# A change to a kernel

A Trainium2 kernel in raw Bass. Each change is traced through the code before it is run; then its result is given, and at the end why.

## The inputs

From the reference program:

~~~python
kernel_name = 'mk_recurrent_d2_jaxref_r4_d6d27f'
~~~

The reference program's inputs, by name, type and shape:

~~~text
L0_attn_x: float32 [4, 1024, 256]
L0_attn_proj_mat: float32 [16, 128]
L0_attn_wq: float32 [256, 256]
L0_attn_bq: float32 [256]
L0_attn_wk: float32 [256, 256]
L0_attn_bk: float32 [256]
L0_attn_wv: float32 [256, 256]
L0_attn_bv: float32 [256]
L0_attn_wo: float32 [256, 256]
L0_attn_bo: float32 [256]
L0_attn_ln1_g: float32 [256]
L0_attn_ln1_b: float32 [256]
L0_attn_w1: float32 [256, 1024]
L0_attn_b1: float32 [1024]
L0_attn_w2: float32 [1024, 256]
L0_attn_b2: float32 [256]
L0_attn_ln2_g: float32 [256]
L0_attn_ln2_b: float32 [256]
L0_ffn_W_r: float32 [256, 256]
L0_ffn_W_k: float32 [256, 256]
L0_ffn_W_v: float32 [256, 256]
L0_ffn_mu_r: float32 [256]
L0_ffn_mu_k: float32 [256]
L1_attn_W_in: float32 [1024, 256]
L1_attn_conv_w: float32 [512, 4]
L1_attn_conv_b: float32 [512]
L1_attn_W_xproj: float32 [48, 512]
L1_attn_W_dt: float32 [512, 16]
L1_attn_b_dt: float32 [512]
L1_attn_A_log: float32 [512, 16]
L1_attn_D_skip: float32 [512]
L1_attn_W_out: float32 [256, 512]
L1_ffn_gate_W: float32 [256, 8]
L1_ffn_gate_b: float32 [8]
L1_ffn_W1: float32 [8, 256, 512]
L1_ffn_b1: float32 [8, 512]
L1_ffn_W2: float32 [8, 512, 256]
L1_ffn_b2: float32 [8, 256]
L1_ffn_ln_gamma: float32 [256]
L1_ffn_ln_beta: float32 [256]
~~~

## The kernel

This version passes the check below. Parts that the changes do not touch are left out, as marked.

~~~python
import numpy as np
from contextlib import ExitStack
import concourse.bass as bass
from concourse import mybir
F32 = mybir.dt.float32
BF16 = mybir.dt.bfloat16
I32 = mybir.dt.int32
ALU = mybir.AluOpType
ACT = mybir.ActivationFunctionType
AX = mybir.AxisListType
B, L, D = 4, 1024, 256
P = 128
TB = L // P
NT = B * TB
KD = D // P
CH = 512
NC_ = L // CH
EPS = 1e-5
H, DH, M = 16, 16, 128
# ... lines 20 to 24 left out
E, HE = 8, 512
# ... lines 26 to 56 left out
def phase_a(nc, g):
    at, use, taken = {}, {}, [0, 0, 0]
    for i, job in enumerate(SEQ):
        at[job] = i
# ... lines 61 to 63 left out
    with ctx:
        def sb(name, shape, dt=F32):
            return ctx.enter_context(nc.sbuf_tensor(name, shape, dt))
        def sem(name):
            return ctx.enter_context(nc.semaphore(name))
# ... lines 69 to 80 left out
        ident = sb("ident_a", [P, P])
# ... lines 82 to 128 left out
        h_ok = sem("h_ok"); mix_ok = sem("mix_ok"); part_ok = sem("mix_parts"); th_ok = sem("th_ok")
# ... lines 130 to 165 left out
        with nc.Block() as block:
# ... lines 167 to 241 left out
            def _(pool):
# ... lines 243 to 263 left out
                def mixture(b, i):
                    dst = (xr, xk)[i]
# ... lines 266 to 320 left out
            def _(dv):
                v_ = nc.vector
                def prepare():
# ... lines 324 to 328 left out
                    src = prj
                    for i in range(3):
                        v_.tensor_copy(prs[:, i, :], src[:, :]).then_inc(proj_split, 1)
                        if i < 2:
# ... lines 333 to 335 left out
                            src = prl
# ... lines 337 to 355 left out
                def batch(b, last):
                    n = [2 * LN_LINKS]
                    def link(k):
                        n[0] += k
                        dv.wait_ge(dve, b * DVE_LINKS + n[0])
# ... lines 361 to 559 left out
            def _(pe):
                mm = nc.tensor.matmul
# ... lines 562 to 633 left out
                def batch(b, last):
                    def key_turns(s):
# ... lines 636 to 641 left out
                        for tt in range(2):
                            for hd in range(4):
                                i, e = divmod(hd, 2)
                                t = 2 * tp + tt
                                at = i * CH + tt * 2 * M + e * M
# ... lines 647 to 751 left out
DI, NS, DC, DR = 512, 16, 4, 16
KI = DI // P
STEPS = KI * NS
NBB, NCB, NH, NU = 3, 4, 3, KI + 1
FIRST = ([("conv", m, c) for m in range(KI) for c in range(NC_)]
         + [("bc", 0, c) for c in range(NC_)] + [("dt", 0, c) for c in range(NC_)])
FILL = {
# ... lines 759 to 772 left out
    (3, 4): ("bc", 0, 0, 0), (3, 5): ("bc", 0, 0, 1), (3, 6): ("bc", 0, 1, 0), (3, 7): ("bc", 0, 1, 1),
    (3, 8): ("dt", 0, 0, 0), (3, 9): ("dt", 0, 1, 0), (3, 11): ("z", 3, 0, 0), (3, 12): ("z", 3, 1, 0),
}
FILL0 = {
# ... lines 777 to 783 stand in the diff
def batch_of(b, kind, m):
    if kind == "out":
        return b - 1
    return b if kind == "dt" and m else b + 1
# ... lines 788 to 793 stand in the diff
            return batch_of(b, kind, k), kind, k, c, piece
    return None
def half_jobs():
    at = {}
    for kind, m, c in FIRST:
        at[0, kind, m, c] = len(at)
# ... lines 800 to 804 left out
    for c in range(4):
        at[B - 1, "out", 0, c] = len(at)
    return at
DRIVE = (8, 10, 12, 12)
# ... lines 809 to 816 stand in the diff
        def sb(name, shape, dt=F32):
            return ctx.enter_context(nc.sbuf_tensor(name, shape, dt))
        def sem(name):
            return ctx.enter_context(nc.semaphore(name))
        early = g["early"]
        rows = g["rows"]
        xi4 = rows[:, 0:KI * (DC - 1 + L)].rearrange("p (m t) -> p m t", m=KI)
        late = sb("late", [P, 10 * L])
        def part(of, at, shape, dt=F32):
            n = int(np.prod(shape))
            v = of[:, at:at + n]
            v = v if dt is F32 else v.bitcast(dt)
            if len(shape) == 2:
                return v.rearrange("p (a b) -> p a b", b=shape[1])
            if len(shape) == 3:
                return v.rearrange("p (a b c) -> p a b c", b=shape[1], c=shape[2])
            return v
# ... lines 834 to 841 left out
        pr = part(late, 3 * L, [NH, L])
        dB = part(late, 6 * L, [2, L])
        dt = part(late, 8 * L, [2, L])
        w_bc, w_dt, acol, taps, vecs, one, ident = (g[n] for n in ("w_bc", "w_dt", "acol", "taps", "vecs", "one", "ident_m"))
# ... lines 846 to 853 stand in the diff
        so = sb("m_so", [P, TB, D])
        pos = sb("pos", [P, 2, NT], I32)
        ent = sb("ent", [P, 2, NT, 4], I32)
        texp = sb("texp", [P, 2, NTILE], I32)
# ... lines 858 to 868 stand in the diff
            taken[0] += int(np.prod(shape))
            assert taken[0] <= 8 * L
            return part(late, at, shape, dt)
        eidx_i = table([NT, E], I32); eidx = table([NT, E]); jidx_i = table([NTILE, E], I32); jidx = table([NTILE, E])
        keep = table([E, NT]); one8 = table([E]); m8 = table([NT]); ex = table([NT, E])
        srt = table([NT, 8]); srti = table([NT, 8], mybir.dt.uint32); idf = table([NT, 2])
        oh = table([NT, E]); tot = table([E, NT]); inc = table([E, NT]); a8 = table([NT, E]); cnt = table([4, E])
# ... lines 876 to 891 stand in the diff
        pT1, pM1, pM2, pT2 = Q
        dA, du, _, Y = (q[:, :, :].rearrange("p a b -> p (a b)") for q in Q)
        X = [Q[2][:, i, :] for i in range(2)]
        R0, R1 = Q[3][:, 0, :], Q[3][:, 1, :]
        w_ok, in_ok, x_in = (g[n] for n in ("m_w_in", "m_in_ok", "m_x_in"))
        wo_in = sem("m_wo_in"); skip_ok = sem("m_skip_ok"); dus_ok = sem("m_dus_ok"); prep = sem("m_prep"); diag_ok = sem("m_diag"); a_ok = sem("m_a_ok")
        bc_st = sem("m_bc_stored"); stored = sem("m_stored")
        b_in = [sem(f"m_b_in{i}") for i in range(NBB)]
        c_in = [sem(f"m_c_in{i}") for i in range(NCB)]
        x_full = sem("m_x_full"); x_read = sem("m_x_read")
        sig_ok = sem("m_sig_ok"); silu_ok = sem("m_silu_ok"); soft_ok = sem("m_soft_ok"); dt_ok = sem("m_dt_ok"); du_ok = sem("m_du_ok")
# ... lines 903 to 911 stand in the diff
        ln = sem("e_ln"); fn = sem("e_fn"); sl = sem("e_silu"); fin = sem("e_fin"); og_out = [sem(f"e_og_out{i}") for i in range(NF)]; f_out = sem("e_out")
        def tile_at(b, kind, m):
            return b * NQT + (TILES if b else TILES0).index((kind, m))
        half = lambda ap, c: ap[:, c * CH:(c + 1) * CH]
        turns_of = [len(range(i, NTILE, NR)) for i in range(NR)]
        one_hot_at = []
        with nc.Block() as block:
            @block.sync
# ... lines 920 to 926 stand in the diff
                sp.wait_ge(pads, 1)
# ... lines 928 to 936 stand in the diff
                    sp.wait_ge(bc_st, 16 * (b + 1))
                def next_input(b):
                    sp.wait_ge(x_full, AT[b - 1, "z", 3, 1] + 1)
                    sp.dma_start(xT[:, :, :], g["xn1T_s"][b]).then_inc(x_in, 16)
                def store_out(b):
                    sp.wait_ge(x_read, AT[b, "out", 0, 3] + 1)
                    sp.dma_start(g["mx_s"][b * L:(b + 1) * L, 0:D].rearrange("(t p) d -> p t d", p=P), so[:, :, :]).then_inc(stored, 16)
                def rows_in(b, i):
                    n = b * STEPS + i
                    row = lambda j: g["bc_s"][b, j:j + 1, :].to_broadcast([P, L])
                    if n >= NBB:
                        sp.wait_ge(dB_ok, n - NBB + 1)
                    sp.dma_start(bb[:, n % NBB, :], row(i % NS)).then_inc(b_in[n % NBB], 16)
# ... lines 950 to 955 stand in the diff
                        rows_in(b, i)
# ... lines 957 to 960 left out
                        if i == 8 and b == B - 1:
                            sp.wait_ge(sc, 64 * 16)
# ... lines 963 to 989 stand in the diff
                nc.gpsimd.memset(xi[:, :, 0:DC - 1], 0.0).then_inc(prep, 1)
                nc.gpsimd.memset(dr[:, :], 1.0).then_inc(prep, 1)
                nc.gpsimd.memset(ipad[:, :, :], 0).then_inc(cst, 1)
                pool.wait_ge(cst, 1)
# ... lines 994 to 1007 stand in the diff
                def silu(b, kind, m):
                    q = tile_at(b, kind, m)
                    dst = (u if kind == "conv" else zs)[:, (b * KI + m) % NU, :]
                    pool.wait_ge(sig_ok, 3 * q + 3)
                    nc.gpsimd.tensor_tensor(dst, dst, sig[:, q % 2, :], ALU.mult).then_inc(silu_ok, 1)
                def rate(t):
                    pool.wait_ge(soft_ok, 2 * t + 2)
                    nc.gpsimd.tensor_tensor(dt[:, t % 2, :], dt[:, t % 2, :], soft[:, :], ALU.add).then_inc(dt_ok, 1)
                def drive(t):
                    pool.wait_ge(dt_ok, t + 1)
                    pool.wait_ge(silu_ok, tile_at(t // KI, "conv", t % KI) + 1)
                    pool.wait_ge(du_ok, t)
                    nc.gpsimd.tensor_tensor(dus[:, :], dt[:, t % 2, :], u[:, t % NU, :], ALU.mult).then_inc(dus_ok, 1)
                def times_c(b, i):
                    n = b * STEPS + i
                    pool.wait_ge(c_in[n % NCB], 16 * (n // NCB) + 16)
                    if n >= NH:
                        pool.wait_ge(y_full, n - NH + 1)
                    pool.wait_ge(h_ok, n + 1)
                    nc.gpsimd.tensor_tensor(pr[:, n % NH, :], h[:, n % NH, :], cb[:, n % NCB, :], ALU.mult).then_inc(pr_ok, 1)
# ... lines 1028 to 1065 left out
                pool.wait_ge(pads, 33)
                def enter(i):
# ... lines 1068 to 1073 stand in the diff
                        if b in (1, 2) and i % 2:
                            enter(((b - 1) * STEPS + i) // 2)
                        besides(b, i // NS, i % NS)
# ... lines 1077 to 1091 stand in the diff
                pool.wait_ge(stored, 16 * B)
                def second_rows(n):
# ... lines 1094 to 1112 stand in the diff
            def _(ac):
                A = nc.scalar.activation
# ... lines 1115 to 1124 left out
                def evacuate(b, kind, m, c):
                    at = AT[b, kind, m, c]
                    t = b * KI + m
                    ac.wait_ge(x_full, at + 1)
                    src = X[at % 2]
                    if kind == "x":
                        if m >= 2 or b:
                            ac.wait_ge(x_full, AT[b - (m < 2), "conv", (m - 2) % KI, 1] + 1)
                        A(xi[:, m % 2, DC - 1 + c * CH:DC - 1 + (c + 1) * CH], src[:, :], ACT.Identity).then_inc(x_read, 1)
                    elif kind == "conv":
                        if t >= NU:
                            ac.wait_ge(skip_ok, t - NU + 1)
                            driven(t - NU)
                        A(half(u[:, t % NU, :], c), src[:, :], ACT.Identity, bias=vecs[:, 0, m:m + 1]).then_inc(x_read, 1)
                    elif kind == "z":
                        if t >= NU:
                            ac.wait_ge(yg_ok, t - NU + 1)
                        A(half(zs[:, t % NU, :], c), src[:, :], ACT.Identity).then_inc(x_read, 1)
                    elif kind == "bc":
                        if b:
                            ac.wait_ge(bc_st, 16 * b)
                        A(half(dr[0:DR, :], c), src[2 * NS:2 * NS + DR, :], ACT.Identity)
                        A(half(bc[:, :], c), src[0:2 * NS, :], ACT.Identity).then_inc(x_read, 1)
                    elif kind == "dt":
                        if t:
                            ac.wait_ge(dt_ok, t)
                        if t >= 2:
                            driven(t - 2)
                            ac.wait_ge(dA_ok, (t - 1) * NS)
                        A(half(dt[:, t % 2, :], c), src[:, :], ACT.Relu)
                        A(half(soft[:, :], c), src[:, :], ACT.Abs).then_inc(x_read, 1)
                    else:
                        if b:
                            ac.wait_ge(stored, 16 * b)
                        A(so[:, 2 * c:2 * c + 2, :].rearrange("p t d -> p (t d)"), src[:, :], ACT.Identity).then_inc(x_read, 1)
# ... lines 1160 to 1318 left out
                for b in range(B):
                    for i in range(STEPS):
# ... lines 1321 to 1329 left out
                            block1(b, s)
                        elif m == 2:
# ... lines 1332 to 1342 stand in the diff
                    if q >= 2:
                        ac.wait_ge(m1, q - 1)
                    A(xsT[:, q % 2, :], pT1[:, q % 2, 0:KD * P], ACT.Identity).then_inc(t1c, 1)
# ... lines 1346 to 1351 left out
                def hidden_turned(r, n):
                    q = r * NTILE + n
                    ac.wait_ge(t2, q + 1)
                    if q >= 2:
                        ac.wait_ge(m2, q - 1)
# ... lines 1357 to 1361 left out
                def silu(n):
                    ac.wait_ge(fn, n + 1)
                    A(f[:, n % NF, :], f[:, n % NF, :], ACT.Silu).then_inc(sl, 1)
                for r in range(2):
# ... lines 1366 to 1368 left out
                    for n in range(NTILE):
                        hidden_turned(r, n)
                        if n + 1 < NTILE:
# ... lines 1372 to 1380 stand in the diff
                v_ = nc.vector
                lg = g["lg"]
                v_.tensor_reduce(m8, lg[:, :, :], AX.X, ALU.max).then_inc(rt, 1)
                dv.wait_ge(rt, 1)
                v_.tensor_tensor(ex, lg[:, :, :], m8.unsqueeze(2).to_broadcast([P, NT, E]), ALU.subtract).then_inc(rt, 1)
                dv.wait_ge(rt, 2)
                dv.wait_ge(w_ok, 16 * g["loads"])
                for m in range(KI):
                    for k in range(DC):
                        v_.tensor_scalar(tapd[:, m, k, :], ident[:, :], taps[:, m, k:k + 1], None, ALU.mult).then_inc(diag_ok, 1)
                dv.wait_ge(a_ok, 1)
                v_.tensor_scalar(acol[:, :, :], acol[:, :, :], -1.0, None, ALU.mult).then_inc(a_ok, 1)
# ... lines 1393 to 1399 left out
                def route():
# ... lines 1401 to 1408 left out
                    for t in range(NT):
                        v_.max_index(srti[:, t, :], srt[:, t, :], ex[:, t, :]).then_inc(rt, 1)
# ... lines 1411 to 1417 stand in the diff
                        step(v_.tensor_copy(ent[:, r, :, 3].bitcast(F32), srt[:, :, r]))
                        if r:
# ... lines 1420 to 1437 left out
                        step(v_.tensor_tensor(jge, jidx, over_t(cnt[:, 1, :], NTILE), ALU.is_ge))
                        step(v_.tensor_reduce(jf, jge, AX.X, ALU.add))
# ... lines 1440 to 1454 stand in the diff
                    dv.wait_ge(du_ok, t + 1)
                    if n >= 2:
                        dv.wait_ge(h_ok, n - 1)
                    v_.tensor_tensor(dB[:, n % 2, :], du[:, :], bb[:, n % NBB, :], ALU.mult).then_inc(dB_ok, 1)
                def scan(n):
                    dv.wait_ge(dA_ok, n + 1)
                    dv.wait_ge(dB_ok, n + 1)
                    if n >= NH:
                        dv.wait_ge(pr_ok, n - NH + 1)
                    v_.tensor_tensor_scan(h[:, n % NH, :], dA[:, :], dB[:, n % 2, :], 0.0, ALU.mult, ALU.add).then_inc(h_ok, 1)
                def gate(t):
                    dv.wait_ge(y_full, (t + 1) * NS)
                    dv.wait_ge(silu_ok, tile_at(t // KI, "z", t % KI) + 1)
                    if t >= KI:
                        dv.wait_ge(x_full, AT[t // KI - 1, "out", 0, 3] + 1)
                    v_.tensor_tensor(yT[:, t % KI, :], zs[:, t % NU, :], Y[:, :], ALU.mult).then_inc(yg_ok, 1)
                route()
                dv.wait_ge(soft_ok, 2)
                v_.tensor_tensor(dt[:, 0, :], dt[:, 0, :], soft[:, :], ALU.add).then_inc(dt_ok, 1)
                dv.wait_ge(dt_ok, 1)
                dv.wait_ge(silu_ok, tile_at(0, "conv", 0) + 1)
                v_.tensor_tensor(du[:, :], dt[:, 0, :], u[:, 0, :], ALU.mult).then_inc(du_ok, 1)
                times_b(0)
                for n in range(B * STEPS):
                    scan(n)
                    if n + 1 < B * STEPS:
                        times_b(n + 1)
# ... lines 1482 to 1487 stand in the diff
                        dv.wait_ge(r1_out[n % 3], 16 * (n // 3))
                    w = ext[:, 0, n, 3:4].bitcast(F32)
                    if n == 0:
                        dv.wait_ge(b2_in, 16)
                    e = dv.value_load(texp[0:1, 0, n:n + 1], min_val=0, max_val=E - 1)
# ... lines 1493 to 1512 stand in the diff
                def normalise(q):
                    var, y, y2 = (rs[:, i, :] for i in range(3))
                    link(v_.tensor_scalar(var, mv[:, q % 2, :, 1], EPS, None, ALU.add))
# ... lines 1516 to 1521 left out
                    for i in range(GROUP):
                        dst = f[:, (q * GROUP + i) % NF, :]
                        v_.scalar_tensor_tensor(dst, dst, mv[:, q % 2, i, 0:1], gamma[:, 0, :], ALU.subtract, ALU.mult).then_inc(ln, 1)
                    c[0] += GROUP
                    dv.wait_ge(ln, c[0])
                    for i in range(GROUP):
                        dst = f[:, (q * GROUP + i) % NF, :]
# ... lines 1529 to 1548 stand in the diff
                mm = nc.tensor.matmul
                pe.wait_ge(w_ok, 16 * g["loads"])
                pe.wait_ge(in_ok, 16)
                done = [0]
                def half_job(b, kind, m, c, piece=0):
                    at = AT[b, kind, m, c]
                    dst = X[at % 2]
                    if piece == 0 and at >= 2:
                        pe.wait_ge(x_read, at - 1)
                    if kind in ("x", "z"):
                        pe.wait_ge(x_in, b * 16 + 16)
                        for k in range(KD):
                            ins = mm(dst[:, :], w_in[:, k, (m + KI * (kind == "z")) * P:(m + KI * (kind == "z") + 1) * P],
                                     half(xT[:, k, :], c), start=(k == 0), stop=(k == KD - 1))
                    elif kind == "conv":
                        src = xi[:, m % 2, :] if b else xi4[:, m, :]
                        if b:
                            pe.wait_ge(x_read, AT[b, "x", m, c] + 1)
                        else:
                            pe.wait_ge(prep, 1)
                            pe.wait_ge(diag_ok, (m + 1) * DC)
                        for k in range(2 * piece, 2 * piece + 2):
                            ins = mm(dst[:, :], tapd[:, m, k, :], src[:, c * CH + k:c * CH + k + CH],
                                     start=(k == 0), stop=(k == DC - 1), skip_group_check=True)
                    elif kind == "bc":
                        pe.wait_ge(silu_ok, tile_at(b, "conv", 3) + 1)
                        for k in range(2 * piece, 2 * piece + 2):
                            ins = mm(dst[0:2 * NS + DR, :], w_bc[:, k, :], half(u[:, (b * KI + k) % NU, :], c),
                                     start=(k == 0), stop=(k == KI - 1), skip_group_check=True)
                    elif kind == "dt":
# ... lines 1579 to 1590 stand in the diff
                        ins.then_inc(x_full, 1)
                def first_rows():
                    for k in range(KI):
                        pe.wait_ge(silu_ok, tile_at(0, "conv", k) + 1)
                        for c in range(NC_):
                            at = AT[0, "bc", 0, c]
                            if k == 0:
                                pe.wait_ge(x_read, at - 1)
                            ins = mm(X[at % 2][0:2 * NS + DR, :], w_bc[:, k, :], half(u[:, k, :], c),
                                     start=(k == 0), stop=(k == KI - 1), skip_group_check=True)
                            if k == KI - 1:
                                assert at == done[0]
                                done[0] += 1
                                ins.then_inc(x_full, 1)
                def add_state(n):
                    pe.wait_ge(pr_ok, n + 1)
                    if n % NS == 0:
                        pe.wait_ge(skip_ok, n // NS + 1)
                    for c in range(NC_):
                        ins = mm(half(Y, c), ident[:, :], half(pr[:, n % NH, :], c),
# ... lines 1611 to 1617 stand in the diff
                    mm(R1.rearrange("p (a n) -> p a n", a=2), ones[:, :], twice, start=True, stop=True).then_inc(rt_pe, 1)
                for kind, m, c in FIRST:
                    if (kind, c) == ("bc", 0):
# ... lines 1621 to 1628 left out
                for b in range(B):
                    for i in range(STEPS):
# ... lines 1631 to 1636 left out
                            add_state(n - 3)
                            add_state(n - 2)
# ... lines 1639 to 1657 stand in the diff
                    if q == 0:
                        pe.wait_ge(w1_in, 16 * E)
# ... lines 1660 to 1665 left out
                def hidden_turned(r, n):
# ... lines 1667 to 1670 left out
                    for k in range(HE // P):
                        ins = nc.tensor.transpose(pT2[:, q % 2, k * P:(k + 1) * P], hs[:, q % 2, k * P:(k + 1) * P], ident[:, :])
                    ins.then_inc(t2, 1)
                def rows_out(r, n):
# ... lines 1675 to 1694 stand in the diff
                            hidden(r, n + 1)
                        if n + 2 < NTILE:
                            turned_in(r, n + 2)
                        rows_out(r, n)
def scan_weights(nc, g, sp):
    matrix = lambda ap: ap.rearrange("(k p) n -> p k n", p=P)
    with nc.allow_non_contiguous_dma(reason="small weights, once"):
# ... lines 1702 to 1706 left out
        for dst, src in pairs:
            sp.dma_start(dst, src).then_inc(g["m_w_in"], 16)
    g["loads"] = len(pairs)
def first_input(g, sp):
    e = g["early"]
    sp.dma_start(e[:, 0:2 * L].rearrange("p (k n) -> p k n", k=KD), g["W_inT"].rearrange("(k p) n -> p k n", p=P)).then_inc(g["m_in_ok"], 16)
# ... lines 1713 to 1719 stand in the diff
                            ("taps", [P, KI, DC]), ("vecs", [P, 2, KI]), ("one", [P, 1]), ("ident_m", [P, P])):
# ... lines 1721 to 1750 left out
~~~

## The check

Each version is built for the chip and then run in the instruction-level simulator with its race detector on. The run must end, and the outputs must be finite and agree with the reference within bounds. A version can fail by a data race, a semaphore race, a deadlock, NaN or inf, wrong values, a read of memory that it has not written, or a refusal by the build. The simulator fills memory that was never written with NaN and refuses most reads of bytes that still belong to an earlier tile. The race detector takes semaphore waits and drains, with what follows from them, as order. Queue order serves between TensorE's matmuls and transposes, except in the row-tile case below; on another engine it does not order a compute instruction's write after an earlier compute instruction's read, whatever the distance. It also counts as data races, when nothing orders them, two engines on one PSUM bank and 32-partition quadrant, reads included; two matmuls from different row tiles of one tiling mode into one bank and quadrant; and two Pool instructions in which different Q7 cores both read or both write the same 16 partitions, the cores being counted from each operand's start partition. A wait on an engine's compute instruction covers its earlier compute instructions. Most reads of SBUF or PSUM bytes last written under another tensor's name are refused, padding included.

## Change 1, to the kernel above

~~~diff
--- before.py
+++ after.py
@@ -777,7 +777,7 @@
     (0, 0): ("z", 0, 0, 0), (0, 1): ("z", 0, 1, 0), (0, 5): ("z", 1, 0, 0), (0, 6): ("z", 1, 1, 0),
     (0, 7): ("z", 2, 0, 0), (0, 8): ("z", 2, 1, 0), (0, 9): ("z", 3, 0, 0), (0, 10): ("z", 3, 1, 0),
 }
-PIECES = {"x": 1, "z": 1, "dt": 1, "conv": 2, "bc": 2, "out": 2}
+PIECES = {"x": 1, "z": 1, "dt": 1, "conv": 2, "bc": 2, "out": 2, "part": 2}
 TILES = (("conv", 0), ("z", 0), ("conv", 1), ("z", 1), ("conv", 2), ("conv", 3), ("z", 2), ("z", 3))
 TILES0 = tuple(("conv", m) for m in range(KI)) + tuple(("z", m) for m in range(KI))
 NQT = len(TILES)
@@ -788,6 +788,8 @@
 def filler(b, m, s):
     if b == 0 and (m, s) in FILL0:
         return (0,) + FILL0[m, s]
+    if b == B - 1 and m == KI - 1 and 4 <= s < 12:
+        return b, "part", 0, (s - 4) // 2, s % 2
     if (m, s) in FILL:
         kind, k, c, piece = FILL[m, s]
         if 0 <= batch_of(b, kind, k) < B:
@@ -809,8 +811,13 @@
 SKIP = 2
 NTILE = 39
 GROUP = 3
-NR, NF, LAG = 6, 9, 6
-ND = E * D // P
+LOAD_W1 = (4, 14, 17, 24, 27, 30, 38, 42)
+LOAD_W2 = (10, 20, 34, 46)
+LOAD_B2 = 52
+NR, NF, LAG, NX = 6, 9, 6, 8
+FINISH = [[n - LAG] if n >= LAG - 1 else [] for n in range(NTILE)]
+FINISH[NTILE - 2] = [NTILE - 8, NTILE - 7]
+FINISH[NTILE - 1] = [NTILE - 6, NTILE - 5, NTILE - 4]
 def phase_me(nc, g):
     AT = half_jobs()
     with ExitStack() as ctx:
@@ -846,8 +853,8 @@
         w_out = sb("mw_out", [P, KI, D])
         dus = sb("dus", [P, L])
         xi = sb("m_xi", [P, 2, DC - 1 + L])
-        zs = sb("m_zs", [P, NU, L])
-        u = sb("m_u", [P, NU, L])
+        zu = sb("m_zu", [P, NU, 2, L])
+        zs, u = zu[:, :, 0, :], zu[:, :, 1, :]
         yT = sb("m_yT", [P, KI, L])
         bc = sb("m_bc", [2 * NS, L])
         dr = sb("m_dr", [2 * DR, L])
@@ -858,11 +865,11 @@
         ext = sb("ext", [P, 2, NTILE, 4], I32)
         gamma = sb("gamma", [P, 2, D])
         b1c = sb("e_b1c", [P, E * HE // P])
-        brow = sb("e_brow", [P, ND])
-        brs = sb("e_brs", [P, ND])
-        bsp = sb("e_bsp", [P, 3, ND], BF16)
-        bias3 = sb("e_bias3", [3, E * D], BF16)
-        ones3 = sb("e_ones3", [3, P], BF16)
+        row0 = sb("e_row0", [1, D])
+        vic = sb("e_vic", [P, 1], I32)
+        vicf = sb("e_vicf", [P, 1])
+        dest = sb("e_dest", [P, NTILE], I32)
+        destf = sb("e_destf", [P, 2, NTILE])
         taken = [0]
         def table(shape, dt=F32):
             at = taken[0]
@@ -876,16 +883,19 @@
         jge = table([NTILE, E]); jf = table([NTILE]); posf = table([NT])
         tri = table([P]); ones = table([P]); ipad = table([NTILE, 4], I32)
         e_w1 = part(early, 0, [KD, E * HE])
-        e_w2 = part(rows, 0, [HE // P, E * D])
+        e_w2 = [xi[:, :, :].rearrange("p m t -> p (m t)")[:, 0:E * D]] + [zu[:, k, :, :].rearrange("p a t -> p (a t)") for k in (1, 2, 3)]
+        b2 = zu[:, 4, :, :].rearrange("p a t -> p (a t)")
+        f = part(rows, 0, [NF, D])
+        mx = part(rows, NF * D, [NX, 2 * D])
         at_e = [0]
         def tile(shape):
             at = at_e[0]
             at_e[0] += int(np.prod(shape))
-            assert at_e[0] <= 10 * L
+            assert at_e[0] <= 8 * L
             return part(late, at, shape)
-        rr = tile([NR, 2 * D]); out1 = tile([3, 2 * D]); mx = tile([4, 2 * D])
-        b2 = u[:, :, :].rearrange("p m t -> p (m t)")[:, 0:E * D]
-        f = zs[:, :, :].rearrange("p m t -> p (m t)")[:, 0:NF * D].rearrange("p (n d) -> p n d", d=D)
+        rest = tile([NR - 2, 2 * D]); out1 = tile([3, 2 * D])
+        first = part(late, 8 * L, [2, 2 * D])
+        row = lambda n: first[:, n % NR, :] if n % NR < 2 else rest[:, n % NR - 2, :]
         xsT = tile([2, KD * P]); hs = tile([2, HE]); hT = tile([2, HE])
         st = sb("st_e", [P, 2, GROUP, 6]); mv = sb("mv_e", [P, 2, GROUP, 2]); rs = sb("rs_e", [P, 4, GROUP]); spare = sb("spare_e", [P, 1])
         Q = [ctx.enter_context(nc.psum_tensor(f"m_Q{i}", [P, 2, CH], F32)) for i in range(4)]
@@ -903,9 +913,9 @@
         dA_ok = sem("m_dA_ok"); dB_ok = sem("m_dB_ok")
         h_ok = sem("m_h_ok"); pr_ok = sem("m_pr_ok"); y_full = sem("m_y_full"); yg_ok = sem("m_yg_ok")
         cst = sem("e_const"); rt = sem("e_route"); rt_pe = sem("e_route_pe"); rt_act = sem("e_route_act"); rt_ok = sem("e_route_ok")
-        pads = sem("e_pads"); sc = sem("e_scattered"); ext_in = sem("e_ext_in"); bs = sem("e_bias_split"); b3_in = sem("e_bias_in")
+        pads = sem("e_pads"); sc = sem("e_scattered"); ext_in = sem("e_ext_in"); vic_in = sem("e_vic_in"); dest_ok = sem("e_dest_ok"); row0_ok = sem("e_row0_ok")
         e_in = sem("e_small_in"); w1_in = sem("e_w1_in"); w2_in = sem("e_w2_in"); b2_in = sem("e_b2_in")
-        r_in = [sem(f"e_row_in{i}") for i in range(NR)]; mx_in = [sem(f"e_mx_in{i}") for i in range(4)]
+        r_in = [sem(f"e_row_in{i}") for i in range(NR)]; mx_in = [sem(f"e_mx_in{i}") for i in range(NX)]
         t1 = sem("e_t1"); t1c = sem("e_t1c"); m1 = sem("e_m1"); m1c = sem("e_m1c")
         t2 = sem("e_t2"); t2c = sem("e_t2c"); m2 = sem("e_m2"); m2c = sem("e_m2c")
         row_ok = sem("e_row_ok"); r1_out = [sem(f"e_r1_out{i}") for i in range(3)]
@@ -920,7 +930,6 @@
             def _(sp):
                 sp.dma_start(w_out[:, :, :], g["W_outT"].rearrange("(k p) n -> p k n", p=P)).then_inc(wo_in, 16)
                 with nc.allow_non_contiguous_dma(reason="small weights, once"):
-                    sp.dma_start(brow[:, :], g["e_b2"].rearrange("e n -> (e n)").rearrange("(p n) -> p n", p=P)).then_inc(e_in, 16)
                     sp.dma_start(b1c[:, :], g["e_b1"].rearrange("e (k p) -> p (e k)", p=P)).then_inc(e_in, 16)
                 for i, n in enumerate(("ln_gamma", "ln_beta")):
                     sp.dma_start(gamma[:, i, :], g[n].rearrange("(a n) -> a n", a=1).to_broadcast([P, D])).then_inc(e_in, 16)
@@ -928,9 +937,6 @@
                 with nc.allow_non_contiguous_dma(reason="16 bytes a row"):
                     for r in range(2):
                         sp.dma_start(g[f"ext{r}_s"].rearrange("(t p) w -> p t w", p=P), ipad).then_inc(pads, 16)
-                sp.wait_ge(bs, 5)
-                for i in range(3):
-                    sp.dma_start(bias3[i:i + 1, :].rearrange("a (p n) -> a p n", n=ND), bsp[:, i, :]).then_inc(b3_in, 16)
                 def store_rows(b):
                     sp.wait_ge(x_read, AT[b, "bc", 0, 1] + 1)
                     sp.dma_start(g["bc_s"][b], bc[:, :]).then_inc(bc_st, 16)
@@ -950,6 +956,23 @@
                     if n >= NCB:
                         sp.wait_ge(pr_ok, n - NCB + 1)
                     sp.dma_start(cb[:, n % NCB, :], row(NS + i % NS)).then_inc(c_in[n % NCB], 16)
+                def expert_weights(i):
+                    if i in LOAD_W1:
+                        e = LOAD_W1.index(i)
+                        if e == 0:
+                            sp.wait_ge(silu_ok, B * NQT)
+                        sp.dma_start(e_w1[:, :, e * HE:(e + 1) * HE], g["e_W1"][e].rearrange("(k p) n -> p k n", p=P)).then_inc(w1_in, 16)
+                    if i in LOAD_W2:
+                        k = LOAD_W2.index(i)
+                        if k == 0:
+                            sp.wait_ge(x_full, AT[B - 1, "conv", 3, 1] + 1)
+                        else:
+                            sp.wait_ge(yg_ok, (B - 1) * KI + k)
+                        sp.dma_start(e_w2[k].rearrange("p (e n) -> p e n", e=E), g["e_W2"][:, k * P:(k + 1) * P, :].rearrange("e p n -> p e n")).then_inc(w2_in, 16)
+                    if i == LOAD_B2:
+                        sp.wait_ge(yg_ok, B * KI - 1)
+                        sp.dma_start(b2[:, :], g["e_b2"].rearrange("e n -> (e n)").rearrange("(a n) -> a n", a=1).to_broadcast([P, E * D])).then_inc(b2_in, 16)
+                        sp.dma_start(vic[:, :], g["ext1_s"][0:1, 2:3].to_broadcast([P, 1])).then_inc(vic_in, 16)
                 store_rows(0)
                 for b in range(B):
                     for i in range(STEPS):
@@ -963,27 +986,20 @@
                             with nc.allow_non_contiguous_dma(reason="16 bytes a row"):
                                 for r in range(2):
                                     sp.dma_start(ext[:, r, :, :], g[f"ext{r}_s"].rearrange("(t p) w -> p t w", p=P)).then_inc(ext_in, 16)
-                        if b == B - 1 and i >= 24 and i % 4 == 0 and (i - 24) // 4 < E:
-                            e = (i - 24) // 4
-                            if e == 0:
-                                sp.wait_ge(silu_ok, B * NQT)
-                            sp.dma_start(e_w1[:, :, e * HE:(e + 1) * HE], g["e_W1"][e].rearrange("(k p) n -> p k n", p=P)).then_inc(w1_in, 16)
+                        if b == B - 1:
+                            expert_weights(i)
                         if i == STEPS - 4 and b + 1 < B:
                             store_rows(b + 1)
-                sp.wait_ge(pr_ok, B * STEPS)
-                for e in range(E):
-                    sp.dma_start(e_w2[:, :, e * D:(e + 1) * D], g["e_W2"][e].rearrange("(k p) n -> p k n", p=P)).then_inc(w2_in, 16)
-                sp.wait_ge(yg_ok, B * KI)
-                sp.dma_start(b2[:, :], g["e_b2"].rearrange("e n -> (e n)").rearrange("(a n) -> a n", a=1).to_broadcast([P, E * D])).then_inc(b2_in, 16)
                 store_out(B - 1)
                 for n in range(NTILE):
                     sp.wait_ge(row_ok, 2 * n + 2)
                     sp.dma_start(g["r1_s"][n * P:(n + 1) * P, :], out1[:, n % 3, :]).then_inc(r1_out[n % 3], 16)
                 for i in range(NF):
                     sp.wait_ge(og_out[i], 16 * len(range(i, NTILE, NF)))
-                for b in range(B):
-                    sp.dma_start(g["out"][b], g["og_s"][b * L:(b + 1) * L, :]).then_inc(f_out, 16)
-                sp.wait_ge(f_out, 16 * B)
+                sp.wait_ge(row0_ok, 1)
+                v = sp.value_load(ext[0:1, 1, 0, 2:3], min_val=0, max_val=B * L - 1)
+                sp.dma_start(g["out"].rearrange("b n d -> (b n) d")[bass.ds(v, 1), :], row0[:, :]).then_inc(f_out, 16)
+                sp.wait_ge(f_out, 16)
             @block.gpsimd
             def _(pool):
                 nc.gpsimd.memset(xi4[:, :, 0:DC - 1], 0.0).then_inc(prep, 1)
@@ -994,14 +1010,13 @@
                 nc.gpsimd.iota(ipad[:, :, 2], pattern=[[P, NTILE]], base=B * L, channel_multiplier=1).then_inc(pads, 1)
                 nc.gpsimd.memset(ones[:, :], 1.0).then_inc(cst, 1)
                 nc.gpsimd.memset(one8[:, :], 1.0).then_inc(cst, 1)
-                nc.gpsimd.memset(ones3[:, :], 1.0).then_inc(cst, 1)
                 nc.gpsimd.memset(keep[:, :, :], 1.0).then_inc(cst, 1)
                 nc.gpsimd.iota(eidx_i[:, :, :], pattern=[[0, NT], [1, E]], base=0, channel_multiplier=0).then_inc(cst, 1)
                 nc.gpsimd.iota(jidx_i[:, :, :], pattern=[[1, NTILE], [0, E]], base=0, channel_multiplier=0).then_inc(cst, 1)
                 for r in range(2):
                     for i in ((0, 1, 2), (1, 2))[r]:
                         nc.gpsimd.iota(ent[:, r, :, i], pattern=[[P, NT]], base=0, channel_multiplier=1).then_inc(cst, 1)
-                pool.wait_ge(cst, 12)
+                pool.wait_ge(cst, 11)
                 nc.gpsimd.memset(keep[:, :, 0:1], 0.0).then_inc(cst, 1)
                 nc.gpsimd.affine_select(out=tri[:, :], in_=ones[:, :], compare_op=ALU.is_gt, fill=0.0, base=0,
                                         pattern=[[1, P]], channel_multiplier=-1).then_inc(cst, 1)
@@ -1068,6 +1083,10 @@
                     r, t = divmod(i, NT)
                     nc.gpsimd.indirect_dma_start(g[f"ext{r}_s"], bass.IndirectOffsetOnAxis(ap=pos[:, r, t:t + 1], axis=0),
                                                  ent[:, r, t, :], None).then_inc(sc, 16)
+                def index(r, n, i):
+                    return bass.IndirectOffsetOnAxis(ap=ext[:, r, n, i:i + 1], axis=0)
+                def first_rows(n):
+                    nc.gpsimd.indirect_dma_start(row(n)[:, 0:D], None, g["xn1_s"].rearrange("b n d -> (b n) d"), index(0, n, 0)).then_inc(r_in[n % NR], 16)
                 for b in range(B):
                     for i in range(STEPS):
                         times_c(b, i)
@@ -1077,15 +1096,17 @@
                         t = b * KI + i // NS
                         if i % NS == DRIVE[i // NS] and t + 1 < B * KI:
                             drive(t + 1)
+                        if b == B - 1 and i == STEPS - 8:
+                            pool.wait_ge(ext_in, 32)
+                            pool.wait_ge(dA_ok, (B * KI - 1) * NS)
+                            first_rows(0)
+                            first_rows(1)
                 pool.wait_ge(yg_ok, B * KI)
-                pool.wait_ge(ext_in, 32)
-                def index(r, n, i):
-                    return bass.IndirectOffsetOnAxis(ap=ext[:, r, n, i:i + 1], axis=0)
-                for n in range(NTILE):
+                for n in range(2, NTILE):
                     if n >= NR:
                         pool.wait_ge(t1, n - NR + 1)
                         pool.wait_ge(row_ok, 2 * (n - NR) + 2)
-                    nc.gpsimd.indirect_dma_start(rr[:, n % NR, 0:D], None, g["xn1_s"].rearrange("b n d -> (b n) d"), index(0, n, 0)).then_inc(r_in[n % NR], 16)
+                    first_rows(n)
                 for i in range(3):
                     pool.wait_ge(r1_out[i], 16 * len(range(i, NTILE, 3)))
                 pool.wait_ge(row_ok, 2 * NTILE)
@@ -1094,19 +1115,20 @@
                     if n >= NR:
                         pool.wait_ge(t1, NTILE + n - NR + 1)
                         pool.wait_ge(m2c, NTILE + n - NR + 1)
-                    nc.gpsimd.indirect_dma_start(rr[:, n % NR, :], None, g["r1_s"], index(1, n, 0)).then_inc(r_in[n % NR], 16)
+                    nc.gpsimd.indirect_dma_start(row(n), None, g["r1_s"], index(1, n, 0)).then_inc(r_in[n % NR], 16)
                 def last_rows(n):
-                    if n >= 4:
-                        pool.wait_ge(fin, 2 * (n - 4) + 2)
-                    nc.gpsimd.indirect_dma_start(mx[:, n % 4, :], None, g["mx_s"], index(1, n, 1)).then_inc(mx_in[n % 4], 16)
+                    if n >= NX:
+                        pool.wait_ge(fin, 2 * (n - NX) + 2)
+                    nc.gpsimd.indirect_dma_start(mx[:, n % NX, :], None, g["mx_s"], index(1, n, 1)).then_inc(mx_in[n % NX], 16)
                 def finished(n):
                     pool.wait_ge(fin, 2 * n + 2)
-                    nc.gpsimd.indirect_dma_start(g["og_s"], index(1, n, 2), f[:, n % NF, :], None).then_inc(og_out[n % NF], 16)
+                    nc.gpsimd.indirect_dma_start(g["out"].rearrange("b n d -> (b n) d"), bass.IndirectOffsetOnAxis(ap=dest[:, n:n + 1], axis=0), f[:, n % NF, :], None).then_inc(og_out[n % NF], 16)
+                pool.wait_ge(dest_ok, 1)
                 for n in range(NTILE + 2 * LAG):
                     if n < NTILE:
                         second_rows(n)
-                    if 0 <= n - LAG - 4 < NTILE:
-                        last_rows(n - LAG - 4)
+                    if 0 <= n - LAG + 2 < NTILE:
+                        last_rows(n - LAG + 2)
                     if n >= 2 * LAG:
                         finished(n - 2 * LAG)
             @block.scalar
@@ -1332,11 +1354,11 @@
                             block2(b, s)
                         elif b + 1 < B:
                             block3(b, s)
-                for c in range(4):
-                    evacuate(B - 1, "out", 0, c)
+                        elif s in (6, 8, 10, 12):
+                            evacuate(b, "part", 0, (s - 6) // 2)
                 nc.scalar.preload_act_table_set("silu_and_others")
-                ac.wait_ge(yg_ok, B * KI)
-                ac.wait_ge(e_in, 64)
+                ac.wait_ge(y_full, B * STEPS)
+                ac.wait_ge(e_in, 48)
                 def turned_in(r, n):
                     q = r * NTILE + n
                     ac.wait_ge(t1, q + 1)
@@ -1372,9 +1394,10 @@
                             hidden(r, n + 1)
                         if n + 2 < NTILE:
                             turned_in(r, n + 2)
-                        if r and n >= LAG - 1:
-                            silu(n - LAG + 1)
-                for n in range(NTILE - LAG + 1, NTILE):
+                        if r:
+                            for i in FINISH[n]:
+                                silu(i + 1)
+                for n in range(NTILE - GROUP + 1, NTILE):
                     silu(n)
             @block.vector
             def _(dv):
@@ -1411,7 +1434,7 @@
                     k[0] += NT
                     dv.wait_ge(rt, k[0])
                     step(v_.tensor_copy(idf, srti[:, :, 0:2]))
-                    dv.wait_ge(cst, 14)
+                    dv.wait_ge(cst, 13)
                     step(v_.tensor_copy(eidx, eidx_i))
                     step(v_.tensor_copy(jidx, jidx_i))
                     for r in range(2):
@@ -1440,15 +1463,6 @@
                         step(v_.tensor_scalar(jf, jf, float(E - 1), None, ALU.min))
                         step(v_.tensor_copy(texp[:, r, :], jf))
                     v_.memset(rs[:, 0, 0:1], 0.0).then_inc(rt_ok, 1)
-                    dv.wait_ge(pads, 33)
-                    dv.wait_ge(e_in, 64)
-                    for i in range(3):
-                        src = brs if i else brow
-                        v_.tensor_copy(bsp[:, i, :], src[:, :]).then_inc(bs, 1)
-                        if i < 2:
-                            dv.wait_ge(bs, 2 * i + 1)
-                            v_.tensor_tensor(brs[:, :], src[:, :], bsp[:, i, :], ALU.subtract).then_inc(bs, 1)
-                            dv.wait_ge(bs, 2 * i + 2)
                 def times_b(n):
                     t = n // NS
                     dv.wait_ge(b_in[n % NBB], 16 * (n // NBB) + 16)
@@ -1482,6 +1496,12 @@
                     if n >= NS and n % NS == 1:
                         gate(n // NS - 1)
                 gate(B * KI - 1)
+                dv.wait_ge(x_read, AT[B - 1, "part", 0, 3] + 1)
+                for c in range(4):
+                    at = AT[B - 1, "out", 0, c]
+                    dv.wait_ge(x_full, at + 1)
+                    v = so[:, 2 * c:2 * c + 2, :].rearrange("p t d -> p (t d)")
+                    v_.tensor_tensor(v, X[at % 2], v, ALU.add).then_inc(x_read, 1)
                 def boost(n):
                     dv.wait_ge(m2, n + 1)
                     if n >= 3:
@@ -1493,20 +1513,23 @@
                     m = out1[:, n % 3, D:]
                     v_.tensor_tensor(m, pM2[:, n % 2, 0:D], b2[:, bass.ds(e * D, D)], ALU.add).then_inc(m2c, 1)
                     dv.wait_ge(m2c, n + 1)
-                    v_.scalar_tensor_tensor(out1[:, n % 3, 0:D], m, 0.5, rr[:, n % NR, 0:D], ALU.mult, ALU.add).then_inc(row_ok, 1)
-                    v_.scalar_tensor_tensor(m, m, w, rr[:, n % NR, 0:D], ALU.mult, ALU.add).then_inc(row_ok, 1)
+                    v_.scalar_tensor_tensor(out1[:, n % 3, 0:D], m, 0.5, row(n)[:, 0:D], ALU.mult, ALU.add).then_inc(row_ok, 1)
+                    v_.scalar_tensor_tensor(m, m, w, row(n)[:, 0:D], ALU.mult, ALU.add).then_inc(row_ok, 1)
                 c = [0]
                 def link(ins):
                     ins.then_inc(ln, 1)
                     c[0] += 1
                     dv.wait_ge(ln, c[0])
                 def fuse(n):
-                    dv.wait_ge(m2, NTILE + n + 1)
                     if n >= NF:
                         dv.wait_ge(og_out[n % NF], 16 * (n // NF))
                     w = ext[:, 1, n, 3:4].bitcast(F32)
+                    e = dv.value_load(texp[0:1, 1, n:n + 1], min_val=0, max_val=E - 1)
+                    dv.wait_ge(r_in[n % NR], 16 * (turns_of[n % NR] + n // NR + 1))
+                    link(v_.scalar_tensor_tensor(row(n)[:, D:], b2[:, bass.ds(e * D, D)], w, row(n)[:, D:], ALU.mult, ALU.add))
+                    dv.wait_ge(m2, NTILE + n + 1)
                     dst = f[:, n % NF, :]
-                    v_.scalar_tensor_tensor(dst, pM2[:, (NTILE + n) % 2, 0:D], w, rr[:, n % NR, D:], ALU.mult, ALU.add).then_inc(m2c, 1)
+                    v_.scalar_tensor_tensor(dst, pM2[:, (NTILE + n) % 2, 0:D], w, row(n)[:, D:], ALU.mult, ALU.add).then_inc(m2c, 1)
                     dv.wait_ge(m2c, NTILE + n + 1)
                     link(v_.bn_stats(st[:, n // 3 % 2, n % 3, :], dst))
                     link(v_.bn_aggr(mv[:, n // 3 % 2, n % 3, :], st[:, n // 3 % 2, n % 3, :]))
@@ -1529,20 +1552,36 @@
                         v_.scalar_tensor_tensor(dst, dst, y[:, i:i + 1], gamma[:, 1, :], ALU.mult, ALU.add).then_inc(fn, 1)
                 def finish(n):
                     dv.wait_ge(sl, n + 1)
-                    dv.wait_ge(mx_in[n % 4], 16 * (n // 4) + 16)
+                    dv.wait_ge(mx_in[n % NX], 16 * (n // NX) + 16)
                     dst = f[:, n % NF, :]
-                    v_.tensor_tensor(dst, dst, mx[:, n % 4, 0:D], ALU.mult).then_inc(fin, 1)
+                    v_.tensor_tensor(dst, dst, mx[:, n % NX, 0:D], ALU.mult).then_inc(fin, 1)
                     dv.wait_ge(fin, 2 * n + 1)
-                    v_.tensor_tensor(dst, dst, mx[:, n % 4, D:], ALU.add).then_inc(fin, 1)
+                    v_.tensor_tensor(dst, dst, mx[:, n % NX, D:], ALU.add).then_inc(fin, 1)
+                    if n == 0:
+                        dv.wait_ge(fin, 2)
+                        v_.tensor_copy(row0[:, :], f[0:1, 0, :]).then_inc(row0_ok, 1)
+                def destinations():
+                    dv.wait_ge(ext_in, 32)
+                    dv.wait_ge(vic_in, 16)
+                    c, d = destf[:, 0, :], destf[:, 1, :]
+                    link(v_.tensor_copy(vicf[:, :], vic[:, :]))
+                    link(v_.tensor_copy(c, ext[:, 1, :, 2]))
+                    link(v_.tensor_scalar(d, c, float(B * L), None, ALU.is_ge))
+                    link(v_.scalar_tensor_tensor(d, c, vicf[:, 0:1], d, ALU.subtract, ALU.mult))
+                    link(v_.tensor_tensor(c, c, d, ALU.subtract))
+                    v_.tensor_copy(dest[:, :], c).then_inc(dest_ok, 1)
                 for n in range(NTILE):
                     boost(n)
+                    if n == 0:
+                        destinations()
                 for n in range(NTILE):
                     fuse(n)
-                    if n >= LAG:
-                        finish(n - LAG)
+                    for i in FINISH[n]:
+                        if i >= 0:
+                            finish(i)
                     if n % GROUP == GROUP - 1:
                         normalise(n // GROUP)
-                for n in range(NTILE - LAG, NTILE):
+                for n in range(NTILE - GROUP, NTILE):
                     finish(n)
             @block.tensor
             def _(pe):
@@ -1579,12 +1618,13 @@
                         pe.wait_ge(x_read, AT[b, "bc", 0, c] + 1)
                         ins = mm(dst[:, :], w_dt[:, m * P:(m + 1) * P], half(dr[0:DR + 1, :], c), start=True, stop=True)
                     else:
-                        pe.wait_ge(yg_ok, b * KI + KI)
+                        some = range(KI - 1) if kind == "part" else (KI - 1,) if b == B - 1 else range(KI)
+                        pe.wait_ge(yg_ok, b * KI + some[-1] + 1)
                         if b == 0:
                             pe.wait_ge(wo_in, 16)
-                        for k in range(KI):
+                        for k in some:
                             ins = mm(dst[:, piece * D:(piece + 1) * D], yT[:, k, (2 * c + piece) * P:(2 * c + piece + 1) * P], w_out[:, k, :],
-                                     start=(k == 0), stop=(k == KI - 1), skip_group_check=True)
+                                     start=(k == some[0]), stop=(k == some[-1]), skip_group_check=True)
                     if piece == PIECES[kind] - 1:
                         assert at == done[0]
                         done[0] += 1
@@ -1611,7 +1651,7 @@
                                  start=False, stop=(n % NS == NS - 1), skip_group_check=True)
                     ins.then_inc(y_full, 1)
                 def count(r):
-                    pe.wait_ge(cst, 14)
+                    pe.wait_ge(cst, 13)
                     pe.wait_ge(rt, one_hot_at[r])
                     twice = oh.rearrange("p t e -> p (t e)").unsqueeze(1).to_broadcast([P, 2, NT * E])
                     mm(R0.rearrange("p (a n) -> p a n", a=2), tri[:, :], twice, start=True, stop=True).then_inc(rt_pe, 1)
@@ -1639,19 +1679,21 @@
                         if n and s not in (1, 2):
                             add_state(n - 1)
                 add_state(B * STEPS - 1)
-                for c in range(4):
-                    for piece in range(2):
-                        half_job(B - 1, "out", 0, c, piece)
-                pe.wait_ge(b3_in, 48)
-                pe.wait_ge(x_read, len(AT))
                 def turned_in(r, n):
                     q = r * NTILE + n
                     pe.wait_ge(r_in[n % NR], 16 * (r * turns_of[n % NR] + n // NR + 1))
                     if q >= 2:
                         pe.wait_ge(t1c, q - 1)
                     for k in range(KD):
-                        ins = nc.tensor.transpose(pT1[:, q % 2, k * P:(k + 1) * P], rr[:, n % NR, k * P:(k + 1) * P], ident[:, :])
+                        ins = nc.tensor.transpose(pT1[:, q % 2, k * P:(k + 1) * P], row(n)[:, k * P:(k + 1) * P], ident[:, :])
                     ins.then_inc(t1, 1)
+                pe.wait_ge(h_ok, B * STEPS)
+                turned_in(0, 0)
+                turned_in(0, 1)
+                for c in range(4):
+                    for piece in range(2):
+                        half_job(B - 1, "out", 0, c, piece)
+                pe.wait_ge(x_read, len(AT))
                 def hidden(r, n):
                     q = r * NTILE + n
                     e = pe.value_load(texp[0:1, r, n:n + 1], min_val=0, max_val=E - 1)
@@ -1675,20 +1717,20 @@
                     q = r * NTILE + n
                     e = pe.value_load(texp[0:1, r, n:n + 1], min_val=0, max_val=E - 1)
                     if q == 0:
-                        pe.wait_ge(w2_in, 16 * E)
+                        pe.wait_ge(w2_in, 16 * HE // P)
                     pe.wait_ge(t2c, q + 1)
                     if q >= 2:
                         pe.wait_ge(m2c, q - 1)
                     for k in range(HE // P):
-                        ins = mm(pM2[:, q % 2, 0:D], hT[:, q % 2, k * P:(k + 1) * P], e_w2[:, k, bass.ds(e * D, D)],
-                                 start=(k == 0), stop=(k == HE // P - 1 and r == 0))
-                    if r:
-                        ins = mm(pM2[:, q % 2, 0:D], ones3[:, :], bias3[:, bass.ds(e * D, D)], start=False, stop=True)
+                        ins = mm(pM2[:, q % 2, 0:D], hT[:, q % 2, k * P:(k + 1) * P], e_w2[k][:, bass.ds(e * D, D)],
+                                 start=(k == 0), stop=(k == HE // P - 1))
                     ins.then_inc(m2, 1)
                 for r in range(2):
-                    turned_in(r, 0)
+                    if r:
+                        turned_in(r, 0)
                     hidden(r, 0)
-                    turned_in(r, 1)
+                    if r:
+                        turned_in(r, 1)
                     for n in range(NTILE):
                         hidden_turned(r, n)
                         if n + 1 < NTILE:
@@ -1713,7 +1755,7 @@
     sp.dma_start(e[:, 2 * L:4 * L].rearrange("p (k n) -> p k n", k=KD), g["xn1T_s"][0]).then_inc(g["m_x_in"], 16)
 def blocks(nc, g):
     for name, shape, dt in (("xn1_s", [B, L, D], F32), ("xn1T_s", [B, P, KD, L], F32), ("mx_s", [B * L, 2 * D], F32), ("bc_s", [B, 2 * NS, L], F32),
-                            ("ext0_s", [NTILE * P, 4], I32), ("ext1_s", [NTILE * P, 4], I32), ("r1_s", [NTILE * P, 2 * D], F32), ("st_s", [4, 8, 3, DH, L], BF16), ("og_s", [B * L + NTILE * P, D], F32)):
+                            ("ext0_s", [NTILE * P, 4], I32), ("ext1_s", [NTILE * P, 4], I32), ("r1_s", [NTILE * P, 2 * D], F32), ("st_s", [4, 8, 3, DH, L], BF16)):
         g[name] = nc.dram_tensor(name, shape, dt).ap()
     with ExitStack() as ctx:
         for name, shape in (("early", [P, 8 * L]), ("rows", [P, 8 * L]), ("lg", [P, NT, E]), ("w_bc", [P, KI, 2 * NS + DR]), ("w_dt", [DR + 1, DI]), ("acol", [P, KI, NS]),
~~~

### Trace

1. The diff, in order.
- `PIECES` gains `"part"`. `filler` returns part jobs for b=3, m=3, s=4..11.
- New constants are `LOAD_W1`, `LOAD_W2`, `LOAD_B2`, `NX`, `FINISH`. `ND` goes.
- `zs` and `u` become two views of `zu` [P,5,2,L].
- The bias-split buffers go. `row0`, `vic`, `vicf`, `dest`, `destf` come.
- `e_w2` becomes four views: `xi`, and `zu` slots 1, 2, 3. `b2` is `zu` slot 4. `f` and `mx` sit in `rows`. Row buffers 0 and 1 sit at `late` 8L, the others from `late` 0.
- Semaphores `bs` and `b3_in` go. `vic_in`, `dest_ok`, `row0_ok` come, and `mx_in` has 8.
- Sync: one `e_in` load less. `expert_weights(i)` runs inside the last batch. The copy of `og_s` is replaced by one row-0 store.
- Pool: one `cst` memset less. Early `first_rows(0)` and `first_rows(1)`. Later gathers are renumbered, and the final scatter goes directly to `out`.
- Scalar: evacuates part jobs, waits `y_full`, and follows `FINISH`.
- Vector: adds the last `out` products into `so`, the bias in `fuse`, `destinations`, and row 0.
- Tensor: part jobs, early `turned_in(0, 0)` and `turned_in(0, 1)`, and no bias matmul.
- DRAM `og_s` goes.

2. Do the constant counts agree? The removed `ones3` memset lowers `cst` by one. `pool.wait_ge(cst, 12)` became 11, and both later waits of 14 became 13. `e_in` loses the `brow` load: `b1c` plus two `gamma` rows gives 48, which matches `ac.wait_ge(e_in, 48)`. These close.

3. Can part jobs break the job order? For b=3, FILL entries (3,4) onward would give batch 4, which `0 <= batch_of(...) < B` rejects, so nothing is displaced. Parts take s=4..11 in order, c=0..3 with pieces 0 and 1. Their wait is `yg_ok` ≥ b*KI + some[-1] + 1 = 12+2+1 = 15. `gate(t)` raises `yg_ok` to t+1, so 15 means `gate(14)` is done. `gate` is called under `n % NS == 1` as `gate(n // NS - 1)`. For 14 that is n=241, which is i=49, or m=3, s=1. A part job at s=4 is after that, so this closes.

4. Is `so` accumulated safely? The scalar engine writes `so` for "part" after `stored` ≥ 48. The vector engine waits `x_read` ≥ AT[part,3]+1, then `x_full` for each out job, and adds. The out jobs are last in AT, so `x_read` goes on in order. This closes.

5. Do the early row gathers overwrite live bytes? `first` covers `late` 8L..9L, which is `dt[:, 0, :]`, last used for t=14. Pool waits `dA_ok` ≥ 15*16 = 240, so every dA read of t=14 is done. Pool's own `drive(14)` read is followed by `du_ok` ≥ 15 in `drive(15)`, which rests on `dus_ok`. `ext_in` ≥ 32 covers the indices. Closed.

6. Is `xi` free for `e_w2[0]`? 2*(3+1024) = 2054 elements hold 2048. SP at i=10 waits `x_full` ≥ AT[3,"conv",3,1]+1, the last conv reader. A conv filler in loop b carries data of batch b+1, so this happened in loop 2. Closed.

7. Does the first W1 load stall SP? At i=4 it waits `silu_ok` ≥ 32. The z jobs of batch 3 are multiplied in loop 2, the last at (3,12). The pool line that does the last silu is left out, so whether it comes by step 4 of loop 3 cannot be shown here.

8. Can the waits for W2 slots 1..3 be met from inside SP's loop? SP is also the issuer of the bb and cb rows. Each trip calls `rows_in(b, i)`, which loads row n = b*64+i only, and the consumer waits `b_in[n % NBB]` ≥ 16*(n//NBB)+16. So while SP stands in `expert_weights(i)`, no row past i is available. The diff's wait is `sp.wait_ge(yg_ok, (B - 1) * KI + k)`.
- k=1, i=20: needs 13, `gate(12)`, called at n=209, i=17. SP has issued rows to 20. Met.
- k=2, i=34: needs 14, `gate(13)`, called at n=225, i=33, after `times_b(226)`, which needs row i=34. SP has just issued it. Met with nothing to spare.
- k=3, i=46: needs 15, `gate(14)`, called at n=241, i=49, after `times_b(242)`, which needs row i=50. SP has issued rows up to 46 only.

9. Follow k=3 on all queues. SP issued rows up to n=238 and waits for `yg_ok` = 15. Vector does `scan(238)`, then `times_b(239)`, where `dv.wait_ge(b_in[239 % 3], 16 * 79 + 16)` asks for the load of n=239, which SP would issue at i=47. `yg_ok` stands at 14. Even apart from queue order, `gate(14)` waits `y_full` ≥ 240, which needs `add_state(239)`, hence `pr_ok` ≥ 240, hence `h_ok` ≥ 240, hence the scan of n=239. The circle is closed: SP waits for vector, and vector waits for SP.

10. Could something break the circle? Lines 957 to 960 are left out, but the inner call is `rows_in(b, i)` directly under the loop. A second load per trip would disagree with the one-increment-per-use counts of `b_in` and `c_in`. The printed lines show only `gate` raising `yg_ok`. Prefetch depth does not help, since `rows_in` waits on `dB_ok` for reuse and loads its own n. The passing kernel had no `yg_ok` wait in this loop. Slot 3 held t=13, so the wait is stronger than its buffer needs, but it stands as written.

11. Does `LOAD_B2` = 52 have the same trouble? It waits for 15 at i=52, and `gate(14)` is at i=49. It would be met, but is never reached.

12. Later places, briefly. `f` (9*256) and `mx` (8*512) take 6400 of the 8192 elements in `rows`. Tiles in `late` use 6144 of 8192. Before `turned_in(0, 0)` the wait `h_ok` ≥ 256 frees Q[0]. The row-0 store follows the `og_out` waits. None is met before the stop.

13. Forecast. The circle at i=46 of the last batch is certain on every schedule, because it rests on counts and not on timing. Nothing printed before it races or is refused, and the W1 wait of step 7 would fail the same way if it failed. The run should stop with SP on `yg_ok` ≥ 15 and vector on `b_in[2]`.

Verdict before the run: it deadlocks (chance of passing: 4 in 100).

### Result

The version deadlocked.

~~~text
DeadlockException: Deadlock detected!
simulate(): machine quiescent with 14 timeline(s) still parked — deadlock:
  Core 0: DVE waits for SP, SP waits for DVE.
  Core 0: DVE is stuck at I-17129 (EventSemaphore, just before kernel.py:1472): m_b_in2 (Sem170) is 1264 and must be >= 1280. SP I-7487 (DMACopy, kernel.py:955) would add 16, but comes 1 instruction after I-7485, where SP is stuck; 5 more instructions would add to it.
  Core 0: SP is stuck at I-7485 (DMACopy, kernel.py:971): m_yg_ok (Sem187) is 14 and must be >= 15. DVE I-17158 (TensorTensor, kernel.py:1484) would add 1, but comes 15 instructions after I-17129, where DVE is stuck; 1 more instruction would add to it.
  Core 0: ACT is stuck at I-11329 (Activation, kernel.py:1214): m_dB_ok (Sem183) is 239 and must be >= 240. DVE I-17130 (TensorTensor, kernel.py:1472) would add 1, but comes 1 instruction after I-17129, where DVE is stuck; 16 more instructions would add to it.
  Core 0: PL is stuck at I-8986 (EventSemaphore, just before kernel.py:1042): m_c_in3 (Sem174) is 944 and must be >= 960. SP I-7489 (DMACopy, kernel.py:958) would add 16, but comes 2 instructions after I-7485, where SP is stuck; 4 more instructions would add to it.
  Core 0: PE is stuck at I-21448 (Matmult, kernel.py:1650): m_pr_ok (Sem185) is 239 and must be >= 240. PL I-8987 (TensorTensor, kernel.py:1042) w
~~~

## Trying a fix

Steps 8 and 9 found it: SP parks on `m_yg_ok` 14 of 15 at `i=46`, DVE on `m_b_in2` 1264 of 1280. Slots 1, 2, 3 last hold t=11, 12, 13, so 12, 13, 14 suffice; `LOAD_B2` already waits correctly for t=14.

~~~diff
--- before.py
+++ after.py
@@ -968,5 +968,5 @@
                             sp.wait_ge(x_full, AT[B - 1, "conv", 3, 1] + 1)
                         else:
-                            sp.wait_ge(yg_ok, (B - 1) * KI + k)
+                            sp.wait_ge(yg_ok, (B - 1) * KI + k - 1)
                         sp.dma_start(e_w2[k].rearrange("p (e n) -> p e n", e=E), g["e_W2"][:, k * P:(k + 1) * P, :].rearrange("e p n -> p e n")).then_inc(w2_in, 16)
                     if i == LOAD_B2:
~~~

At `i=46` the wait becomes 14, supplied by `gate(13)` at `i=33`, whose rows are already issued. Each gate follows its tile's `y_full`, so both halves of the `zu` slot are spent. `LOAD_B2` needs `gate(14)` at `i=49`, before 52. Code after the stop has never run: padding rows of several scatters share one row of `out`, which may count as a race, and the early row gathers are new. These keep the forecast below certainty. Chance of passing: 77 in 100.

The patched version failed with a data race.

~~~text
RaceCondition: Single-core race (core 0)
WRITE(out) without proper synchronization with prior op WRITE(out) that updates e_og_out0 to 16, but this WRITE only waited on e_og_out0 >= 0. Both are SDMA packets (numbered per (queue, engine) ring, over the whole run, in the order their producers registered them): prior is packet #125 on SWDGE queue 0 (qPoolDynamic) engine 0; current is packets on SWDGE queue 0 (qPoolDynamic) engines 10,11,12,13,14,15 (#131 on engine 0): one is a single packet on engine 0 and the other is sprayed over several engines, of which that one is not known to move, alone, the bytes both touch, so no ring position i [cut]
[cut]
~~~

### A second try, on top of the first

The first fault is gone and one it hid shows. The cut message names two writes of `out`. If 64 entry scatters and 39 first gathers precede, `second_rows` and `last_rows` add 22 before `finished(0)`, making it #125; `finished(2)` is then #131, likely with padding rows. `destinations()` maps every index of at least B*L to `vic`, the row that tile 0's first row writes, whereas padding indices in `og_s` were distinct. `finished(n)` waits only `fin`; the `og_out` wait in `fuse` reaches back NF tiles, so the current write had counted `e_og_out0` only to 0. Nothing orders packets across engines. The repair here is to complete each scatter before the next begins. Waiting in `finished` for the previous scatter's full count does that and keeps the direct store; SP already waits for all before storing `row0`.

~~~diff
--- before.py
+++ after.py
@@ -1123,4 +1123,6 @@
                 def finished(n):
                     pool.wait_ge(fin, 2 * n + 2)
+                    if n:
+                        pool.wait_ge(og_out[(n - 1) % NF], 16 * ((n - 1) // NF) + 16)
                     nc.gpsimd.indirect_dma_start(g["out"].rearrange("b n d -> (b n) d"), bass.IndirectOffsetOnAxis(ap=dest[:, n:n + 1], axis=0), f[:, n % NF, :], None).then_inc(og_out[n % NF], 16)
                 pool.wait_ge(dest_ok, 1)
~~~

Scatter n now follows the full completion of scatter n-1, and so of every earlier one. The awaited scatter is already issued and needs nothing from Pool, so no circle arises; each count is its semaphore's exact total then. SP's final store restores the shared row. The remaining risk is several padding rows inside one scatter naming that row, which no wait between DMAs can order, and the last lines, which have not yet run. Chance of passing: 77 in 100.

The patched version passed the check.

The run confirms both repairs together and that the check accepts this kernel's padding rows sharing a row within one scatter; the patched version was not run on a chip. The `yg_ok` line cures the deadlock. The second wait orders each scatter after the one before, padded or not, which is more than needed, and gives up their overlap. SP's final store already waited for every scatter's full count and replaced the whole shared row, so the second wait changes no value in `out`: it removes a race whose bytes are overwritten afterwards. Padding rows inside one scatter still write the shared row with no order among them. The Trainium skill's page "DMA: Bandwidth & Descriptors" asks for unique indices within one scatter, since only one duplicate's write lands; here the final store makes it not matter which. That tile 2 holds padding rests on the data, not on a printed line.

## Why change 1 failed

The deciding rule comes from the code: a queue must not wait for an event that needs a load issued later on that queue. The earlier kernel kept the loop clear of this, since it loaded `e_w2` after the step loop. On a chip the version would hang too, because these are the program's own semaphore waits.

Count 14 is enough for `zu` slot 3: its last tile is t = 13, and `gate(13)` reads `zs` only after `y_full` has covered that tile's products.

The runs showed a second fault. Two DMAs that write the same bytes need the first one known complete before the second begins, here by its full completion count, because a write is not ordered after an earlier write within one ring, and nothing is ordered across engines. Before the change `ipad` gave each padding row its own index from B*L on, and `og_s` had rows for them, so no two scatters met. `destinations()` sends them all to one row of `out`. The last store by SP decides that row's value, but it comes after the scatters and orders none of them against another.

The trace in hindsight. Steps 8 and 9 decided the deadlock, and their counts hold. Step 7 left the `silu_ok` ≥ 32 wait open because the last silu call is not printed; SP passed i = 4, so the result settles that it was met. Step 10 rested partly on left-out lines in arguing one load per trip; SP's stop with the load of n = 239 still ahead bears this out. Steps 3 and 6 also lean on unprinted `FILL` entries.

Step 11's wait for 15 at i = 52 was first reached after the first try, and it was met as the step says. Step 12 noted that the row-0 store follows the `og_out` waits, but did not ask whether the scatters before it meet each other in the shared row; the second run showed that they do. The patched version passed with the memory layout that steps 5, 6 and 12 describe.

To carry over. When weight loads with a wait move into the loop of the queue that also issues per-step rows, find the step that raises the awaited count, and check that every row needed up to it is issued before the wait. Derive the count from the last tile that used the slot, not from a later one. When padding rows are redirected to one shared row, look for the order between all the DMAs that write it.
